# A change to a kernel

A Trainium2 kernel in raw Bass. Each change is traced through the code before it is run; then its result is given, and at the end why.

## The inputs

From the reference program:

~~~python
kernel_name = 'mk_gnn_preln_d2_gnn_r32_62fa8a'
~~~

The reference program's inputs, by name, type and shape:

~~~text
x: float32 [1250, 128]
src: int32 [20000]
dst: int32 [20000]
edge_attr_4: float32 [20000, 4]
L0_gnn_W: float32 [128, 128]
L0_gnn_b_W: float32 [128]
L0_gnn_a_src: float32 [128]
L0_gnn_a_dst: float32 [128]
L0_gnn_a_b: float32 [1]
L0_gnn_res_W: float32 [128, 128]
L0_gnn_res_b: float32 [128]
L0_gnn_Wi: float32 [384, 128]
L0_gnn_Wh_g: float32 [384, 128]
L0_gnn_bi: float32 [384]
L0_gnn_bh: float32 [384]
L1_gnn_W_edge: float32 [4, 128, 128]
L1_gnn_b_edge: float32 [4, 128]
L1_gnn_W_ih: float32 [384, 128]
L1_gnn_W_hh: float32 [384, 128]
L1_gnn_b_ih: float32 [384]
L1_gnn_b_hh: float32 [384]
~~~

## The kernel

This version passes the check below. Parts that the changes do not touch are left out, as marked.

~~~python
from contextlib import ExitStack
from collections import namedtuple
import numpy as np
import concourse.bass as bass
from concourse import mybir
ALU = mybir.AluOpType
ACT = mybir.ActivationFunctionType
AX = mybir.AxisListType
F32 = mybir.dt.float32
F16 = mybir.dt.float16
BF16 = mybir.dt.bfloat16
F8 = mybir.dt.float8e4
I32 = mybir.dt.int32
U16 = mybir.dt.uint16
P = 128
N = 1250
E = 20000
TYPES = 4
STEPS = 4
NT = -(-N // P)
NP = NT * P
LAST = N - (NT - 1) * P
ET = -(-E // P)
EFULL = E // P
EREST = E - EFULL * P
GROUP = 6
LANE_PARTS = 3
SIXTH = 10923
WIN = 64
NW = NP // WIN
ETP = -(-ET // GROUP) * GROUP
assert all((n * SIXTH) >> 16 == n // GROUP for n in range(2 * P))
SLOTS = NW * ETP
CELLS = NT * WIN
HALF = CELLS // 2
CH = 256
NCH = NP // CH
BASE = 16
SPLIT = 4096.0
UNIT = 512.0
LOW_NIBBLES = 0x0F0F
EARLY = 6
# ... lines 43 to 48 stand in the diff
def build(nc, x, src, dst, attr, W, b_W, a_src, a_dst, a_b, res_W, res_b, Wi, Wh_g, bi, bh,
          W_edge, b_edge, W_ih, W_hh, b_ih, b_hh, out):
    with ExitStack() as ctx:
        def sb(name, shape, dt):
            return ctx.enter_context(nc.sbuf_tensor(name, shape, dt))
# ... lines 54 to 57 left out
        def sems(tag, names):
            return namedtuple("Semaphores", names)(*(sem(tag + n) for n in names.split()))
        ident = sb("ident", [P, P], F32)
        diff = sb("diff", [P, P], F32)
        ones = sb("ones", [P, P], F32)
        iota = sb("iota", [P, CELLS], F16)
# ... lines 64 to 68 left out
        pick = sb("pick", [P, TYPES, TYPES], F16)
# ... lines 70 to 75 stand in the diff
        def carve(shape, dt, size):
            lo, n = used[0], size * int(np.prod(shape))
# ... lines 78 to 98 left out
        aS = carve([2, CH], F32, 4)
# ... lines 100 to 115 left out
        table = sb("table", [1, 3, NW], I32)
        fields = sb("fields", [P, 3, ETP], F32)
# ... lines 118 to 129 stand in the diff
            "p (a i n b) -> p a i n b", a=2, i=NT, b=2)
# ... lines 131 to 158 stand in the diff
        var_e = sb("var_e", [P, NT], F32)
# ... lines 160 to 167 stand in the diff
            "p (u l) -> p u l", u=GROUP)
        total = sb("total", [P, 2], F32)
        verdict = sb("verdict", [1, 2], F32)
        general = sb("general", [1, 1], I32)
        wn = sb("wn", [P, NWT, P], F32)
        wT = sb("wT", [P, NWT, P], F32)
        brow = sb("brow", [NB, P], F32)
        bcol = sb("bcol", [P, NB], F32)
# ... lines 176 to 178 left out
        big = ps("big", [P, 4, 512])
        small = ps("small", [P, 4, 512])
        psA, psB, psC, psD = (small[:, q] for q in range(4))
# ... lines 182 to 193 stand in the diff
        F = sems("f_", "ps out")
        V = sems("v_", "total total_ps verdict general")
        Z = sems("z_", "weights cells slot pair window counts sums kept biased zero nodes nodes_sb taken")
        block = ctx.enter_context(nc.Block())
        def fwin(f):
            return f.rearrange("p (i d) -> p i d", i=NT)
        def there(n):
            return not isinstance(n, int) or 0 <= n < NT
        def later(n, k=1):
            return not isinstance(n, int) or n >= k
# ... lines 204 to 207 left out
        def slow_tile(s, J, t):
            return NT + (s * NT + J) * TYPES + t
# ... lines 210 to 216 stand in the diff
            sp.wait_ge(C.pads, 4)
# ... lines 218 to 239 left out
        def _(pool):
# ... lines 241 to 250 left out
            g.iota(row_down[:], pattern=[[-P, 2]], base=2 * P, channel_multiplier=-1, **kw).then_inc(C.iota, 1)
            g.iota(iota[:], pattern=[[1, CELLS]], base=0, channel_multiplier=0, **kw).then_inc(C.iota, 1)
            g.memset(one_row[:], 1.0).then_inc(C.const, 1)
# ... lines 254 to 261 stand in the diff
                g.memset(pick[:, t, t:t + 1], UNIT).then_inc(C.const, 1)
            def window_cells(j, half):
                if later(j, 2):
# ... lines 265 to 307 stand in the diff
                    last = g.tensor_tensor(cell_w[:, half], fields[:, 2],
                                           base_w[:, bass.ds(2 * J + half, 1)].to_broadcast([P, ETP]), ALU.subtract)
                last.then_inc(Z.cells, 1)
            pool.wait_ge(V.general, 1)
            flag = pool.value_load(general[0:1, 0:1], min_val=0, max_val=1)
# ... lines 313 to 320 stand in the diff
                    with pool.Fori(0, NT) as J:
                        with pool.Fori(0, TYPES) as t:
                            slow_cells(slow_tile(s, J, t), J)
        @block.scalar
        def _(act):
# ... lines 326 to 343 left out
            def layernorm_relu(r, tiles=range(NT)):
                act.wait_ge(S0.norm, r + 1)
                for i in tiles:
                    last = a.activation(hn[:, i], xn[:, i], ACT.Relu, bias=nmr[:, i:i + 1],
                                        scale=rstd[:, i:i + 1])
                last.then_inc(S0.hn, 1)
            def evac(J, half):
                act.wait_ge(K.window, 2 * J + half + 1)
                if J > 0:
                    act.wait_ge(K.digits, J)
                o = packed[:].rearrange("p (i d) -> p i d", i=NT)[:, :, half * WIN:(half + 1) * WIN]
# ... lines 355 to 413 stand in the diff
                       ).then_inc(S0.w_sb, 1)
            act.wait_ge(S0.w_T, 1)
            a.copy(wT[:, 0:2], psD[:, 0:2 * P].rearrange("p (m o) -> p m o", o=P)).then_inc(S0.w_sb, 1)
            a.copy(bcol[:], psD[:, 2 * P:2 * P + NB]).then_inc(S0.bias_sb, 1)
            layernorm_relu(0)
            act.wait_ge(S0.h_T, 1)
            a.copy(hT[:], smallf[:, 0:NP]).then_inc(S0.h_sb, 1)
# ... lines 421 to 459 stand in the diff
                if not first:
# ... lines 461 to 463 left out
                a.activation(hnb[:, q], bank_n[:, CH:2 * CH], ACT.Identity, bias=gb[:, layer, 3:4],
                             scale=0.5).then_inc(G.rz, 1)
            def cell_new(g, q, first=False):
                act.wait_ge(G.vv, g + 1)
# ... lines 468 to 475 stand in the diff
                    cell_new(c, c % 2, c < 2)
            def slow_counts(n):
                act.wait_ge(Z.window, 2 * n + 3)
                o = count32.rearrange("p (i d) -> p i d", i=NT)
                for half in range(2):
                    last = a.copy(o[:, :, half * WIN:(half + 1) * WIN].rearrange("p (b i) d -> p b i d", b=2),
                                  big[:, 2 * half:2 * half + 2, 0:HALF].rearrange("p b (i d) -> p b i d", d=WIN))
                last.then_inc(Z.counts, 1)
# ... lines 484 to 503 stand in the diff
                a.activation(h16[0][:, tiles, 0], hn[:, tiles], ACT.Copy, scale=SPLIT).then_inc(T.init, 1)
            act.wait_ge(X.hT_ps, 1)
# ... lines 506 to 552 left out
        def _(dve):
            v = nc.vector
            n = [0]
            def link(ins):
                n[0] += 1
                ins.then_inc(S0.chain, 1)
# ... lines 559 to 564 stand in the diff
            link(v.tensor_scalar(tmp_i[:, 1], dst_r, WIN - 1, None, ALU.bitwise_and))
# ... lines 566 to 591 left out
            v.scalar_tensor_tensor(fields_r[:, 1], notb[:, 2], float(BASE ** 3 - BASE ** 2), fields_r[:, 1],
                                   ALU.mult, ALU.add).then_inc(S0.rows, 1)
# ... lines 594 to 600 stand in the diff
            link(v.tensor_tensor(rg_f[:, 1], up, rg_f[:, 0], ALU.subtract))
            link(v.tensor_scalar(rg_i[:, 0], rg_f[:, 1], GROUP - 1.0, float(SIXTH), ALU.add, ALU.mult))
# ... lines 603 to 648 left out
            def read_digits(n):
                dve.wait_ge(K.evac, 2 * n + 2)
                pk = packed[:].rearrange("p (i d) -> p i d", i=NT)
                v.tensor_scalar(nibbles[:, 0, :, n * P:(n + 1) * P], pk, LOW_NIBBLES, None, ALU.bitwise_and)
# ... lines 653 to 681 stand in the diff
                v.scalar_tensor_tensor(lmax_col[:], logit_col[:], SLOPE, logit_col[:], ALU.mult,
# ... lines 683 to 733 stand in the diff
                    dve.wait_ge(G.vv, g)
                v.scalar_tensor_tensor(uu, rz[:, q, 0], 1.0, hnb[:, q], ALU.add, ALU.mult).then_inc(G.uu, 1)
# ... lines 736 to 740 left out
            def cell_back(c, g, q):
# ... lines 742 to 745 left out
                v.scalar_tensor_tensor(ee, rz[:, q, 1], 1.0, dd, ALU.add, ALU.mult).then_inc(G.ee, 1)
                dve.wait_ge(G.ee, g + 1)
# ... lines 748 to 773 stand in the diff
                    if c > 1:
                        layer_sum(c - 2)
                cell_back(NCH - 1, NCH - 1, (NCH - 1) % 2)
                layer_sum(NCH - 2)
                layer_sum(NCH - 1)
            def slow_hots(n, kind):
                dve.wait_ge(Z.cells, n + 1)
                dve.sem_inc(Z.taken, 1)
                for half in range(2):
                    with dve.Fori(0, ETP // GROUP) as k:
                        for u in range(GROUP):
# ... lines 785 to 788 left out
                            v.tensor_scalar(lane_slot[:, u], iota[:, 0:P],
                                            fields[:, 0, bass.ds(GROUP * k + u, 1)], None,
                                            ALU.is_equal).then_inc(Z.pair, 1)
            dve.wait_ge(V.general, 1)
# ... lines 793 to 801 stand in the diff
                v.memset(by_type[:, TYPES * ETP:], 1.0).then_inc(Z.weights, 1)
# ... lines 803 to 821 stand in the diff
            last.then_inc(S0.stats, 1)
# ... lines 823 to 886 left out
        def _(pe):
# ... lines 888 to 903 left out
            def spans():
                for lo in range(0, NP, 512):
                    yield lo, min(NP, lo + 512)
# ... lines 907 to 920 left out
            for lo, hi in spans():
                last = mm(smallf[:, lo:hi], wT[:, W_GAT], hT[:, lo:hi], start=True, stop=True)
            last.then_inc(S0.WhT_ps, 1)
# ... lines 924 to 932 stand in the diff
            def window(j, half, tiles_of):
                if later(j, 2):
                    pe.wait_ge(K.evac, j - 1)
                for b in range(2):
                    mm(big[:, 2 * half + b, 0:HALF], zero16[:, 0:P], zero16[:], start=True, stop=False,
                       skip_group_check=True)
                first, tiles, ahead = tiles_of
                with pe.Fori(0, tiles, GROUP) as k:
# ... lines 941 to 943 left out
                    for u in range(0, GROUP, 2):
# ... lines 945 to 951 left out
                        last.then_inc(K.slot, 2)
                for b in range(2):
# ... lines 954 to 1003 stand in the diff
                for m in range(4):
# ... lines 1005 to 1032 stand in the diff
                bank_rz, bank_n = cell_banks(layer, q)
                r, z, nx, nh = bank_rz[:, 0:CH], bank_rz[:, CH:2 * CH], bank_n[:, 0:CH], bank_n[:, CH:2 * CH]
# ... lines 1035 to 1044 left out
                mm(z, wT[:, wx + 1], aS[:, q], start=False, stop=True, **kw).then_inc(G.gates, 1)
# ... lines 1046 to 1075 stand in the diff
                        nodes_turn(c - 2)
                nodes_turn(NCH - 2)
                nodes_turn(NCH - 1)
            def slow_window(n):
                for half in range(2):
                    pe.wait_ge(Z.counts, n + 1)
                    for b in range(2):
                        mm(big[:, 2 * half + b, 0:HALF], zero16[:, 0:P], zero16[:], start=True, stop=False,
                           skip_group_check=True)
                    with pe.Fori(0, ETP // GROUP) as k:
                        for u in range(GROUP):
# ... lines 1087 to 1091 left out
                            last.then_inc(Z.slot, 1)
                    for b in range(2):
# ... lines 1094 to 1099 stand in the diff
                aggregate(NT - 1)
                pe.wait_ge(S0.w_sb, 5)
                pe.sem_inc(Z.slot, GROUP)
                pe.sem_inc(Z.window, 1)
                pe.sem_inc(Z.counts, 1)
# ... lines 1105 to 1121 stand in the diff
            pe.wait_ge(G.vv, NCH)
# ... lines 1123 to 1260 left out
~~~

## The check

Each version is built for the chip and then run in the instruction-level simulator with its race detector on. The run must end, and the outputs must be finite and agree with the reference within bounds. A version can fail by a data race, a semaphore race, a deadlock, NaN or inf, wrong values, a read of memory that it has not written, or a refusal by the build. The simulator fills memory that was never written with NaN and refuses most reads of bytes that still belong to an earlier tile. The race detector takes semaphore waits and drains, with what follows from them, as order. Queue order serves between TensorE's matmuls and transposes, except in the row-tile case below; on another engine it does not order a compute instruction's write after an earlier compute instruction's read, whatever the distance. It also counts as data races, when nothing orders them, two engines on one PSUM bank and 32-partition quadrant, reads included; two matmuls from different row tiles of one tiling mode into one bank and quadrant; and two Pool instructions in which different Q7 cores both read or both write the same 16 partitions, the cores being counted from each operand's start partition. A wait on an engine's compute instruction covers its earlier compute instructions. Most reads of SBUF or PSUM bytes last written under another tensor's name are refused, padding included.

## Change 1, to the kernel above

~~~diff
--- before.py
+++ after.py
@@ -43,6 +43,7 @@
 SLOPE = 0.2
 EPS = 1e-5
 FAR = 1e30
+LOWEST = -1e20
 PAD_DST = 1 << 13
 W_GAT, W_RES, W_GI, W_GH, W_EDGE, W_IH, W_HH, NWT = 0, 1, 2, 5, 8, 12, 15, 18
 B_W, A_SRC, A_DST, B_RES, B_GI, B_GH, B_IH, B_HH, B_EDGE, NB = 0, 1, 2, 3, 4, 7, 10, 13, 16, 20
@@ -70,6 +71,8 @@
         eps = sb("eps", [P, NT], F32)
         power = sb("power", [P, NT], F32)
         few = sb("few", [P, 1], F32)
+        ident16 = sb("ident16", [P, P], F16)
+        a_rows = sb("a_rows", [P, P], F32)
         far = sb("far", [P, 1], F32)
         store = sb("store", [P, ETP * P], BF16)
         used = [0]
@@ -118,12 +121,11 @@
         cell_w = sb("cell_w", [P, 2, ETP], F32)
         cell_hot = sb("cell_hot", [P, GROUP, CELLS], BF16)
         packed = sb("packed", [P, NT * P], U16)
-        wide = sb("wide", [P, 2 * NT * P], F32)
+        wide = sb("wide", [P, NT * P + (TYPES + 1) * ETP], F32)
         pair_sum = sb("pair_sum", [P, NT * P], U16)
-        halves = wide[:, 0:NT * P].bitcast(U16).rearrange("p (u n) -> p u n", u=2)
-        count = sb("count", [P, 3, NT * P], F16)
+        count = sb("count", [P, NT * P], F32)
         count_sum = sb("count_sum", [P, NT], F32)
-        excess = wide[:, NT * P:NT * P + NT * P // 2].bitcast(BF16)
+        excess = sb("excess", [P, NT * P], BF16)
         excess_sum = sb("excess_sum", [P, NT], F32)
         nibbles = sb("nibbles", [P, 2, NT, NP], U16)
         A8 = nibbles[:].rearrange("p a i n -> p (a i n)").bitcast(F8).rearrange(
@@ -131,28 +133,24 @@
         deg = sb("deg", [TYPES, NP], F32)
         absent = sb("absent", [P, NT * P], F32)
         masked = absent
-        top = sb("top", [P, P], F32)
+        s_rows = sb("s_rows", [P, NT * P], F32)
         top_col = sb("top_col", [P, 1], F32)
         logit_col = sb("logit_col", [P, 1], F32)
         lmax_col = sb("lmax_col", [P, 1], F32)
         shift_col = sb("shift_col", [P, 2], F32)
-        diag = sb("diag", [P, 2, P], F32)
         exp_a = sb("exp_a", [P, NT * P], F32)
         exp_b = sb("exp_b", [P, NT * P], F32)
-        denom = sb("denom", [P, P], F32)
-        denom_r = sb("denom_r", [P, P], F32)
-        s_src = sb("s_src", [P, NT], F32)
-        s_neg = sb("s_neg", [P, NT], F32)
-        s_neg2 = sb("s_neg2", [P, NT], F32)
+        denom = sb("denom", [P, 1], F32)
+        denom_r = sb("denom_r", [P, 1], F32)
         s_dst = sb("s_dst", [P, NT], F32)
         ab_col = sb("ab_col", [P, 1], F32)
         xn = sb("xn", [P, NT, P], F32)
         hn = sb("hn", [P, NT, P], F32)
         hT = sb("hT", [P, NP], F32)
         WhT = sb("WhT", [P, NP], F32)
-        Wh = sb("Wh", [P, NT, P], F32)
-        attnT = sb("attnT", [P, NP], F32)
-        prob = WhT
+        Wh = sb("Wh", [P, NT, P + 1], F32)
+        attn = sb("attn", [P, NT, P], F32)
+        probT = WhT
         biasT = WhT
         stats = sb("stats", [P, NT, 6], F32)
         mv = sb("mv", [P, NT, 2], F32)
@@ -160,8 +158,8 @@
         rstd = sb("rstd", [P, NT], F32)
         nmr = sb("nmr", [P, NT], F32)
         count32 = wide[:, 0:NT * P]
-        assert 2 * NT * P >= NT * P + (TYPES + 1) * ETP
         by_type = wide[:, NT * P:NT * P + (TYPES + 1) * ETP]
+        pair_f8 = pair_sum[:].bitcast(F8).rearrange("p (i d b) -> p i d b", i=NT, b=2)
         spare = nibbles[:].rearrange("p a i n -> p (a i n)")
         sums = spare[:, 0:2 * TYPES * NP].bitcast(F32).rearrange("p (t n) -> p t n", t=TYPES)
         lane_slot = spare[:, 2 * TYPES * NP:2 * TYPES * NP + GROUP * P].bitcast(BF16).rearrange(
@@ -182,12 +180,12 @@
         smallf = small[:].rearrange("p b c -> p (b c)")
         bigf = big[:].rearrange("p b c -> p (b c)")
         L = sems("ld_", "attr src dst x w0 w1 w2 w3 w4 w5 w6 bias ab bedge out")
-        C = sems("c_", "iota pads const ident pool0 free")
+        C = sems("c_", "iota pads const ident ident16 pool0 free")
         S0 = sems("s0_", "chain rows ranks ranks_T best best_T table fields_T fields "
                   "w_T w_sb bias_sb hn stats var rstd norm lanes "
-                  "h_T h_sb WhT_ps WhT Wh_T Wh s_ps s_cols bias2_ps bias2")
-        K = sems("k_", "cellw taken pair slot window evac digits psum_ count excess absent masked top topT colmax "
-                 "logit lmax shift diag shiftrow gaps gap exps probs agg denom recip attn conv deg degsb counted")
+                  "h_T h_sb WhT_ps WhT Wh_T Wh a_rows s_ps s_rows s_dst bias2_ps bias2")
+        K = sems("k_", "cellw taken pair slot window evac digits conv countT absent counted excess rowmax logit "
+                 "lmax shift exps larger probs probT probsb agg denom recip attn deg degsb")
         G = sems("g_", "B_ps B_sb a_ps aS gates rz uu vv n dd ee h turn")
         T = sems("t_", "ps hi lo init init_lo")
         X = sems("x_", "ps sum stats hT_ps hT")
@@ -210,7 +208,13 @@
         def slow_edges(n, half, k, u):
             return (n * 2 + half) * ETP + k * GROUP + u
         def cell_banks(layer, q):
-            return (big[:, 2], big[:, 3]) if layer == 0 and q == 0 else (psC, psD)
+            if layer == 1:
+                return psC, psD
+            return ((big[:, 2], big[:, 3]), (psB, psC))[q]
+        def nodes_bank(c):
+            return psA[:, c % 2 * CH:(c % 2 + 1) * CH]
+        def degree_bank(n):
+            return big[0:TYPES, 2 + n // 4 % 2]
         @block.sync
         def _(sp):
             rest = EFULL - P
@@ -254,8 +258,9 @@
             g.memset(zero16[:], 0.0).then_inc(C.const, 1)
             g.memset(eps[:], EPS).then_inc(C.const, 1)
             g.memset(power[:], -0.5).then_inc(C.const, 1)
-            g.memset(few[:], 1.0 - TYPES * (BASE - 1)).then_inc(C.const, 1)
+            g.memset(few[:], 1.0 - BASE).then_inc(C.const, 1)
             g.memset(ones[:], 1.0).then_inc(C.const, 1)
+            g.memset(Wh[:, :, P:P + 1], 1.0).then_inc(C.const, 1)
             g.memset(pick[:], 0.0).then_inc(C.pool0, 1)
             pool.wait_ge(C.pool0, 1)
             for t in range(TYPES):
@@ -265,43 +270,15 @@
                     pool.wait_ge(K.window, j - 1)
                 g.tensor_tensor(cell_w[:, half], fields[:, 2],
                                 base_w[:, bass.ds(j, 1)].to_broadcast([P, ETP]), ALU.subtract).then_inc(K.cellw, 1)
-            def probabilities(n, counts):
-                pool.wait_ge(K.exps, n + 1)
-                if later(n):
-                    pool.wait_ge(K.agg, n)
-                g.tensor_tensor(prob[:], exp_a[:], counts, ALU.mult).then_inc(K.probs, 1)
-            def mask_scores(n):
-                pool.wait_ge(K.absent, n + 1)
-                g.tensor_tensor(fwin(masked[:]), s_src[:].unsqueeze(2).to_broadcast([P, NT, P]),
-                                fwin(absent[:]), ALU.subtract).then_inc(K.masked, 1)
             def norm_scale(r):
                 pool.wait_ge(S0.stats, r + 1)
                 g.tensor_tensor(var_e[:], mv[:, :, 1], eps[:], ALU.add).then_inc(S0.var, 1)
                 pool.wait_ge(S0.var, r + 1)
                 g.tensor_tensor(rstd[:], var_e[:], power[:], ALU.pow).then_inc(S0.rstd, 1)
-            def turn(J, r):
-                if there(J):
-                    window_cells(2 * J + 1, 1)
-                if there(J - 2):
-                    mask_scores(J - 2)
-                if there(J + 1):
-                    window_cells(2 * J + 2, 0)
-                if there(J - 3):
-                    probabilities(J - 3, count[:, r])
             norm_scale(0)
             pool.wait_ge(S0.fields, 2)
-            window_cells(0, 0)
-            for J in range(2):
-                turn(J, J)
-            pool.wait_ge(S0.s_cols, 3)
-            for J in range(2, 4):
-                turn(J, J % 3)
-            loops = (NT - 5) // 3
-            with pool.Fori(0, loops) as k:
-                for u in range(3):
-                    turn(3 * k + 4 + u, (1 + u) % 3)
-            for J in range(4 + 3 * loops, NT + 3):
-                turn(J, J % 3)
+            for j in range(NW):
+                window_cells(j, j % 2)
             def slow_cells(n, J):
                 pool.wait_ge(Z.window, 2 * n + 1)
                 for half in range(2):
@@ -313,8 +290,6 @@
             with pool.If(flag):
                 with pool.Fori(0, NT) as J:
                     slow_cells(J, J)
-                    mask_scores(NT + J)
-                    probabilities(NT + J, count32)
             norm_scale(1)
             with pool.If(flag):
                 with pool.Fori(0, STEPS) as s:
@@ -355,59 +330,54 @@
                 a.copy(o.rearrange("p (b i) d -> p b i d", b=2),
                        big[:, 2 * half:2 * half + 2, 0:HALF].rearrange("p b (i d) -> p b i d", d=WIN)
                        ).then_inc(K.evac, 1)
-            def count_all(n):
+            def absences(n):
+                act.wait_ge(K.countT, n + 1)
+                if later(n):
+                    act.wait_ge(K.exps, n)
+                a.activation(absent[:], smallf[:, 0:NP], ACT.Relu, bias=far[:, 0:1], scale=-FAR).then_inc(K.absent, 1)
+            def counts_out(n, total=None):
+                if later(n):
+                    act.wait_ge(K.probs, n)
+                a.activation(count[:], smallf[:, 0:NP], ACT.Copy, accum_out=total).then_inc(K.counted, 1)
+            def excesses(n):
+                act.wait_ge(K.counted, n + 1)
                 if n > 0:
                     act.wait_ge(K.excess, n)
-                a.activation(excess, count[:, n % 3], ACT.Copy,
-                             accum_out=count_sum[:, n:n + 1]).then_inc(K.counted, 1)
-            def absences(n, counts):
-                if later(n):
-                    act.wait_ge(K.top, n)
-                a.activation(absent[:], counts, ACT.Relu, bias=far[:, 0:1], scale=-FAR).then_inc(K.absent, 1)
-            def excesses(n):
-                act.wait_ge(K.counted, n + 1)
-                a.activation(excess, count[:, n % 3], ACT.Relu, bias=few[:, 0:1],
+                a.activation(excess[:], count[:], ACT.Relu, bias=few[:, 0:1],
                              accum_out=excess_sum[:, n:n + 1]).then_inc(K.excess, 1)
-            def diagonals(n):
+            def exponentials(n):
                 act.wait_ge(K.shift, n + 1)
                 if later(n):
-                    act.wait_ge(K.shiftrow, n)
-                a.activation(diag[:, 0], ident[:], ACT.Copy, scale=shift_col[:, 0:1])
-                a.activation(diag[:, 1], ident[:], ACT.Copy, scale=shift_col[:, 1:2]).then_inc(K.diag, 1)
-            def gaps(n):
-                act.wait_ge(K.shiftrow, n + 1)
+                    act.wait_ge(K.probT, n)
+                a.activation(exp_a[:], masked[:], ACT.Exp, bias=shift_col[:, 0:1])
+                a.activation(exp_b[:], masked[:], ACT.Exp, bias=shift_col[:, 1:2], scale=SLOPE).then_inc(K.exps, 1)
+            def probs_out(n):
+                act.wait_ge(K.probT, n + 1)
                 if later(n):
-                    act.wait_ge(K.probs, n)
-                    act.wait_ge(K.gap, n)
-                for i in range(NT):
-                    a.activation(exp_a[:, i * P:(i + 1) * P], psA[:, 0:P], ACT.Relu,
-                                 bias=s_neg[:, i:i + 1], scale=-1.0)
-                    last = a.activation(exp_b[:, i * P:(i + 1) * P], psA[:, P:2 * P], ACT.Relu,
-                                        bias=s_neg2[:, i:i + 1], scale=-1.0)
-                last.then_inc(K.gaps, 1)
-            def exponential(n):
-                act.wait_ge(K.gap, n + 1)
-                a.activation(exp_a[:], exp_a[:], ACT.Exp, scale=-1.0).then_inc(K.exps, 1)
-            def degrees(n):
-                act.wait_ge(K.deg, n + 1)
-                a.copy(deg[:, bass.ts(n, P)], psD[0:TYPES, 0:P]).then_inc(K.degsb, 1)
+                    act.wait_ge(K.agg, n)
+                a.copy(probT[:], smallf[:, 0:NP]).then_inc(K.probsb, 1)
+            def attn_out(n, J):
+                act.wait_ge(K.recip, n + 1)
+                a.activation(attn[:, bass.ds(J, 1)].rearrange("p a d -> p (a d)"), psD[:, 0:P], ACT.Copy,
+                             scale=denom_r[:, 0:1]).then_inc(K.attn, 1)
+            def degrees(lo, hi):
+                act.wait_ge(K.deg, hi)
+                a.copy(deg[:, lo * P:hi * P], degree_bank(lo)[:, 0:(hi - lo) * P]).then_inc(K.degsb, 1)
             def turn(J):
                 if there(J - 1):
                     evac(J - 1, 1)
+                if there(J - 3):
+                    probs_out(J - 3)
+                if there(J - 4):
+                    attn_out(J - 4, J - 4)
                 if there(J - 2):
-                    degrees(J - 2)
-                    act.wait_ge(K.count, J - 1)
-                    absences(J - 2, count[:, (J - 2) % 3])
-                if there(J - 3):
-                    gaps(J - 3)
+                    exponentials(J - 2)
                 if there(J):
                     evac(J, 0)
-                if there(J - 3):
-                    exponential(J - 3)
-                if there(J - 2):
-                    count_all(J - 2)
-                    excesses(J - 2)
-                    diagonals(J - 2)
+                if there(J - 1):
+                    absences(J - 1)
+                    counts_out(J - 1, count_sum[:, J - 1:J])
+                    excesses(J - 1)
             def weights(k):
                 act.wait_ge(S0.w_T, 2 + k)
                 a.copy(wT[:, 2 + 4 * k:6 + 4 * k], big[:, k % 2].rearrange("p (m o) -> p m o", o=P)
@@ -421,39 +391,25 @@
             act.wait_ge(S0.WhT_ps, 1)
             act.wait_ge(S0.bias_sb, 1)
             a.activation(WhT[:], smallf[:, 0:NP], ACT.Identity, bias=bcol[:, B_W:B_W + 1]).then_inc(S0.WhT, 1)
+            act.wait_ge(C.const, 7 + TYPES)
+            a.activation(a_rows[:], ones[:], ACT.Copy, scale=bcol[:, A_SRC:A_SRC + 1]).then_inc(S0.a_rows, 1)
             act.wait_ge(S0.s_ps, 1)
             act.wait_ge(L.ab, 16)
-            sc = psD[:, 0:2 * NT].rearrange("p (i c) -> p i c", c=2)
-            a.activation(s_src[:], sc[:, :, 0], ACT.Copy).then_inc(S0.s_cols, 1)
-            a.activation(s_neg[:], sc[:, :, 0], ACT.Copy, scale=-1.0)
-            a.activation(s_neg2[:], sc[:, :, 0], ACT.Copy, scale=-SLOPE).then_inc(S0.s_cols, 1)
-            a.activation(s_dst[:], sc[:, :, 1], ACT.Identity, bias=ab_col[:, 0:1]).then_inc(S0.s_cols, 1)
+            a.copy(s_rows[:], smallf[:, 0:NP]).then_inc(S0.s_rows, 1)
+            a.activation(s_dst[:], psD[:, 0:NT], ACT.Identity, bias=ab_col[:, 0:1]).then_inc(S0.s_dst, 1)
             act.wait_ge(S0.Wh_T, 1)
-            a.copy(Wh[:], smallf[:, 0:NP].rearrange("p (i o) -> p i o", o=P)).then_inc(S0.Wh, 1)
-            for J in range(NT):
+            a.copy(Wh[:, :, 0:P], smallf[:, 0:NP].rearrange("p (i o) -> p i o", o=P)).then_inc(S0.Wh, 1)
+            for J in range(NT + 1):
                 turn(J)
-            evac(NT - 1, 1)
-            act.wait_ge(K.count, NT - 1)
-            absences(NT - 2, count[:, (NT - 2) % 3])
-            gaps(NT - 3)
-            exponential(NT - 3)
-            diagonals(NT - 2)
-            degrees(NT - 2)
-            act.wait_ge(K.count, NT)
-            absences(NT - 1, count[:, (NT - 1) % 3])
-            count_all(NT - 2)
-            excesses(NT - 2)
-            gaps(NT - 2)
             weights(0)
             weights(1)
-            exponential(NT - 2)
-            diagonals(NT - 1)
-            count_all(NT - 1)
-            excesses(NT - 1)
+            degrees(0, 4)
+            turn(NT + 1)
             weights(2)
             weights(3)
-            gaps(NT - 1)
-            degrees(NT - 1)
+            degrees(4, 8)
+            turn(NT + 2)
+            degrees(8, 10)
             def cell_gates(layer, g, q, first=False):
                 bank_rz, bank_n = cell_banks(layer, q)
                 act.wait_ge(G.gates, g + 1)
@@ -468,8 +424,9 @@
                 if not first:
                     act.wait_ge(G.h, g - 1)
                 a.activation(nn[:, q], vv[:, q], ACT.Tanh).then_inc(G.n, 1)
-            def first_cells():
+            def first_cells(after_first):
                 cell_gates(0, 0, 0, True)
+                after_first()
                 for c in range(NCH):
                     if c + 1 < NCH:
                         cell_gates(0, c + 1, (c + 1) % 2, c == 0)
@@ -484,20 +441,18 @@
             act.wait_ge(V.general, 1)
             flag = act.value_load(general[0:1, 0:1], min_val=0, max_val=1)
             with act.If(flag):
-                exponential(NT - 1)
+                attn_out(NT - 1, NT - 1)
                 act.wait_ge(Z.weights, 1)
                 with act.Fori(0, NT) as J:
-                    act.wait_ge(K.probs, NT + J)
                     slow_counts(J)
-                    act.wait_ge(Z.counts, J + 2)
-                    absences(NT + J, count32)
-                    diagonals(NT + J)
-                    gaps(NT + J)
-                    exponential(NT + J)
-                first_cells()
+                    absences(NT + J)
+                    counts_out(NT + J)
+                    exponentials(NT + J)
+                    probs_out(NT + J)
+                    attn_out(NT + J, J)
+                first_cells(lambda: None)
             with act.If(1 - flag):
-                exponential(NT - 1)
-                first_cells()
+                first_cells(lambda: attn_out(NT - 1, NT - 1))
             for k, tiles in enumerate((slice(0, EARLY), slice(EARLY, NT))):
                 layernorm_relu(1, range(tiles.start, tiles.stop))
                 act.wait_ge(S0.hn, 2 + k)
@@ -559,6 +514,7 @@
                 dve.wait_ge(S0.chain, n[0])
             dve.wait_ge(C.iota, 6)
             v.tensor_scalar(ident[:], diff[:], 0.0, None, ALU.is_equal).then_inc(C.ident, 1)
+            v.tensor_scalar(ident16[:], diff[:], 0.0, UNIT, ALU.is_equal, ALU.mult).then_inc(C.ident16, 1)
             v.memset(far[:], FAR).then_inc(C.free, 1)
             dve.wait_ge(L.dst, 48)
             v.tensor_scalar(tmp_i[:, 0], dst_r, 6, None, ALU.logical_shift_right)
@@ -594,7 +550,7 @@
             dve.wait_ge(S0.ranks_T, 1)
             v.tensor_reduce(best40[:], psA[0:2 * NW, 0:2 * P], AX.X, ALU.max).then_inc(S0.best, 1)
             dve.wait_ge(S0.best_T, 1)
-            dve.wait_ge(C.const, 6 + TYPES)
+            dve.wait_ge(C.const, 7 + TYPES)
             up, down = psB[0:1, 0:NW], psB[0:1, NW:2 * NW]
             link(v.tensor_scalar(rg_f[:, 1], down, -1.0, 2.0 * P, ALU.mult, ALU.add))
             link(v.tensor_tensor(rg_f[:, 0], rg_f[:, 1], up, ALU.min))
@@ -653,29 +609,15 @@
                 v.tensor_scalar(nibbles[:, 1, :, n * P:(n + 1) * P], pk, 4, LOW_NIBBLES,
                                 ALU.logical_shift_right, ALU.bitwise_and).then_inc(K.digits, 1)
                 dve.wait_ge(K.digits, n + 1)
+                if later(n):
+                    dve.wait_ge(K.countT, n)
                 v.tensor_tensor(pair_sum[:].rearrange("p (i d) -> p i d", i=NT), nibbles[:, 0, :, n * P:(n + 1) * P],
                                 nibbles[:, 1, :, n * P:(n + 1) * P], ALU.add).then_inc(K.conv, 1)
-                dve.wait_ge(K.conv, n + 1)
-                v.tensor_scalar(halves[:, 0], pair_sum[:], 255, None, ALU.bitwise_and)
-                v.tensor_scalar(halves[:, 1], pair_sum[:], 8, None, ALU.logical_shift_right).then_inc(K.psum_, 1)
-                dve.wait_ge(K.psum_, n + 1)
-                if later(n, 3):
-                    dve.wait_ge(K.probs, n - 2)
-                    dve.wait_ge(K.excess, n - 2)
-                v.tensor_tensor(count[:, n % 3], halves[:, 0], halves[:, 1], ALU.add).then_inc(K.count, 1)
-            def gap(n):
-                dve.wait_ge(K.gaps, n + 1)
-                v.tensor_tensor(exp_a[:], exp_a[:], exp_b[:], ALU.min).then_inc(K.gap, 1)
-            def source_max(n):
-                dve.wait_ge(K.masked, n + 1)
-                if later(n):
-                    dve.wait_ge(K.topT, n)
-                v.tensor_reduce(top[:], masked[:].rearrange("p (i d) -> p d i", i=NT), AX.X,
-                                ALU.max).then_inc(K.top, 1)
-            def shifts(n, J):
-                dve.wait_ge(K.topT, n + 1)
-                v.tensor_reduce(top_col[:], psC[:, 0:P], AX.X, ALU.max).then_inc(K.colmax, 1)
-                dve.wait_ge(K.colmax, n + 1)
+            def row_max(n, J):
+                dve.wait_ge(K.absent, n + 1)
+                v.tensor_tensor_reduce(masked[:], s_rows[:], absent[:], 1.0, LOWEST, ALU.subtract, ALU.max,
+                                       top_col[:, 0:1]).then_inc(K.rowmax, 1)
+                dve.wait_ge(K.rowmax, n + 1)
                 sd = s_dst[:, bass.ds(J, 1)]
                 v.tensor_tensor(logit_col[:], top_col[:], sd, ALU.add).then_inc(K.logit, 1)
                 dve.wait_ge(K.logit, n + 1)
@@ -683,51 +625,52 @@
                                        ALU.max).then_inc(K.lmax, 1)
                 dve.wait_ge(K.lmax, n + 1)
                 if later(n):
-                    dve.wait_ge(K.diag, n)
+                    dve.wait_ge(K.exps, n)
                 v.tensor_tensor(shift_col[:, 0:1], sd, lmax_col[:], ALU.subtract)
                 v.scalar_tensor_tensor(shift_col[:, 1:2], sd, SLOPE, lmax_col[:], ALU.mult,
                                        ALU.subtract).then_inc(K.shift, 1)
-            def normalise(n, J):
+            def weigh(n):
+                dve.wait_ge(K.exps, n + 1)
+                v.tensor_tensor(exp_a[:], exp_a[:], exp_b[:], ALU.max).then_inc(K.larger, 1)
+                dve.wait_ge(K.larger, n + 1)
+                dve.wait_ge(K.counted, n + 1)
+                v.tensor_tensor(exp_a[:], exp_a[:], count[:], ALU.mult).then_inc(K.probs, 1)
+            def reciprocals(n):
                 dve.wait_ge(K.agg, n + 1)
-                v.tensor_scalar(denom[:], psB[:, P:2 * P], 1e-30, None, ALU.max).then_inc(K.denom, 1)
+                v.tensor_scalar(denom[:], psD[:, P:P + 1], 1e-30, None, ALU.max).then_inc(K.denom, 1)
                 dve.wait_ge(K.denom, n + 1)
+                if later(n):
+                    dve.wait_ge(K.attn, n)
                 v.reciprocal(denom_r[:], denom[:]).then_inc(K.recip, 1)
-                dve.wait_ge(K.recip, n + 1)
-                v.tensor_tensor(attnT[:, bass.ts(J, P)], psB[:, 0:P], denom_r[:], ALU.mult).then_inc(K.attn, 1)
             def turn(J):
                 if there(J):
                     one_hots(2 * J, 0, ranges[2 * J])
                 if there(J - 1):
                     read_digits(J - 1)
-                if J >= NT and there(J - 2):
-                    source_max(J - 2)
-                if there(J - 3):
-                    gap(J - 3)
-                if J < NT and there(J - 2):
-                    source_max(J - 2)
                 for j in (2 * J + 1, 2 * J + 2):
                     if j < NW:
                         ranges[j] = edge_tiles(dve, j)
-                if J >= NT and there(J - 2):
-                    shifts(J - 2, J - 2)
+                if there(J - 2):
+                    weigh(J - 2)
                 if there(J):
                     one_hots(2 * J + 1, 1, ranges[2 * J + 1])
-                if there(J - 4):
-                    normalise(J - 4, J - 4)
-                if J < NT and there(J - 2):
-                    shifts(J - 2, J - 2)
+                if there(J - 1):
+                    row_max(J - 1, J - 1)
+                if there(J - 3):
+                    reciprocals(J - 3)
             ranges = {0: edge_tiles(dve, 0)}
-            for J in range(NT + 2):
+            for J in range(NT + 1):
                 turn(J)
             dve.wait_ge(K.counted, NT)
             dve.wait_ge(K.excess, NT)
             v.tensor_reduce(total[:, 0:1], count_sum[:], AX.X, ALU.add)
             v.tensor_reduce(total[:, 1:2], excess_sum[:], AX.X, ALU.add).then_inc(V.total, 1)
             dve.wait_ge(V.total_ps, 1)
-            v.tensor_scalar(verdict[:, 0:1], psC[0:1, 2 * P:2 * P + 1], float(E), None, ALU.not_equal)
-            v.tensor_scalar(verdict[:, 1:2], psC[0:1, 2 * P + 1:2 * P + 2], 0.0, None, ALU.is_gt).then_inc(V.verdict, 1)
+            v.tensor_scalar(verdict[:, 0:1], psD[0:1, 2 * P:2 * P + 1], float(E), None, ALU.not_equal)
+            v.tensor_scalar(verdict[:, 1:2], psD[0:1, 2 * P + 1:2 * P + 2], 0.0, None, ALU.is_gt).then_inc(V.verdict, 1)
             dve.wait_ge(V.verdict, 1)
             v.tensor_tensor(general[:], verdict[:, 0:1], verdict[:, 1:2], ALU.max).then_inc(V.general, 1)
+            turn(NT + 1)
             def cell_front(layer, g, q, first=False):
                 dve.wait_ge(G.rz, g + 1)
                 if later(g):
@@ -748,26 +691,24 @@
                 v.scalar_tensor_tensor(hT[:, cs], ee, 0.5, nn[:, q], ALU.mult, ALU.add).then_inc(G.h, 1)
             def attention_in(c):
                 dve.wait_ge(G.a_ps, c + 1)
-                dve.wait_ge(K.attn, CH // P * (c + 1))
                 if c >= 2:
                     dve.wait_ge(G.gates, c - 1)
-                v.scalar_tensor_tensor(aS[:, c % 2], big[:, c % 2, 0:CH], bcol[:, B_RES:B_RES + 1],
-                                       attnT[:, c * CH:(c + 1) * CH], ALU.add, ALU.add).then_inc(G.aS, 1)
+                v.tensor_scalar(aS[:, c % 2], big[:, c % 2, 0:CH], bcol[:, B_RES:B_RES + 1], None,
+                                ALU.add).then_inc(G.aS, 1)
             def layer_sum(c):
                 dve.wait_ge(X.ps, c + 1)
                 v.tensor_tensor(xn[:, 2 * c:2 * c + 2], xn[:, 2 * c:2 * c + 2],
-                                (psA, psB)[c % 2][:, 0:CH].rearrange("p (i d) -> p i d", d=P),
-                                ALU.add).then_inc(X.sum, 1)
+                                nodes_bank(c).rearrange("p (i d) -> p i d", d=P), ALU.add).then_inc(X.sum, 1)
                 dve.wait_ge(X.sum, c + 1)
                 for i in (2 * c, 2 * c + 1):
                     last = v.bn_stats(stats[:, i], xn[:, i])
                 last.then_inc(X.stats, 1)
-            def first_cells(before_last):
+            def first_cells(after_first):
                 for c in range(NCH):
                     cell_front(0, c, c % 2, c < 2)
+                    if c == 0:
+                        after_first()
                     if c + 2 < NCH:
-                        if c + 2 == NCH - 1:
-                            before_last()
                         attention_in(c + 2)
                     if c > 0:
                         cell_back(c - 1, c - 1, (c - 1) % 2)
@@ -793,9 +734,7 @@
             flag = dve.value_load(general[0:1, 0:1], min_val=0, max_val=1)
             with dve.If(flag):
                 turn(NT + 2)
-                turn(NT + 3)
                 dve.wait_ge(K.deg, NT)
-                dve.wait_ge(K.psum_, NT)
                 for t in range(TYPES):
                     v.tensor_scalar(by_type[:, t * ETP:(t + 1) * ETP], fields[:, 1], float(BASE ** t), None,
                                     ALU.is_equal)
@@ -803,19 +742,16 @@
                 dve.wait_ge(Z.weights, 1)
                 with dve.Fori(0, NT) as J:
                     slow_hots(J, TYPES)
-                    source_max(NT + J)
-                    shifts(NT + J, J)
-                    gap(NT + J)
-                    normalise(NT + J, J)
-                dve.wait_ge(K.attn, 2 * NT)
+                    row_max(NT + J, J)
+                    weigh(NT + J)
+                    reciprocals(NT + J)
                 attention_in(0)
                 attention_in(1)
                 first_cells(lambda: None)
             with dve.If(1 - flag):
                 attention_in(0)
                 attention_in(1)
-                turn(NT + 2)
-                first_cells(lambda: turn(NT + 3))
+                first_cells(lambda: turn(NT + 2))
             dve.wait_ge(X.stats, NCH)
             for i in range(NT):
                 last = v.bn_aggr(mv[:, i], stats[:, i])
@@ -924,9 +860,13 @@
             pe.wait_ge(S0.WhT, 1)
             pe.wait_ge(S0.bias_sb, 1)
             for i in range(NT):
-                last = mm(psD[:, 2 * i:2 * i + 2], WhT[:, i * P:(i + 1) * P], bcol[:, A_SRC:A_DST + 1],
-                          start=True, stop=True)
+                mm(psD[:, i:i + 1], WhT[:, i * P:(i + 1) * P], bcol[:, A_DST:A_DST + 1], start=True, stop=True,
+                   skip_group_check=True)
+            pe.wait_ge(S0.a_rows, 1)
+            for lo, hi in spans():
+                last = mm(smallf[:, lo:hi], a_rows[:], WhT[:, lo:hi], start=True, stop=True)
             last.then_inc(S0.s_ps, 1)
+            pe.wait_ge(S0.s_rows, 1)
             for i in range(NT):
                 last = t_.transpose(smallf[:, i * P:(i + 1) * P], WhT[:, i * P:(i + 1) * P], ident[:])
             last.then_inc(S0.Wh_T, 1)
@@ -954,50 +894,50 @@
                     last = mm(big[:, 2 * half + b, 0:HALF], zero16[:, 0:P], zero16[:], start=False, stop=True,
                               skip_group_check=True)
                 last.then_inc(K.window, 1)
+            def count_turn(n):
+                pe.wait_ge(K.conv, n + 1)
+                if n >= 2:
+                    pe.wait_ge(K.probsb, n - 1)
+                for i in range(NT):
+                    for b in range(2):
+                        last = mm(smallf[:, i * P:(i + 1) * P], pair_f8[:, i, :, b], ident16[:], start=(b == 0),
+                                  stop=(b == 1), skip_group_check=True)
+                last.then_inc(K.countT, 1)
+            def prob_turn(n, counted):
+                pe.wait_ge(K.probs, n + 1)
+                pe.wait_ge(K.absent, counted)
+                pe.wait_ge(K.counted, counted)
+                for i in range(NT):
+                    last = t_.transpose(smallf[:, i * P:(i + 1) * P], exp_a[:, i * P:(i + 1) * P], ident[:])
+                last.then_inc(K.probT, 1)
             def aggregate(n):
-                pe.wait_ge(K.probs, n + 1)
+                pe.wait_ge(K.probsb, n + 1)
                 if later(n):
                     pe.wait_ge(K.attn, n)
                 for i in range(NT):
-                    mm(psB[:, 0:P], Wh[:, i], prob[:, i * P:(i + 1) * P], start=(i == 0), stop=(i == NT - 1),
-                       skip_group_check=True)
-                for i in range(NT):
-                    last = mm(psB[:, P:2 * P], ones[:], prob[:, i * P:(i + 1) * P], start=(i == 0),
+                    last = mm(psD[:, 0:P + 1], probT[:, i * P:(i + 1) * P], Wh[:, i], start=(i == 0),
                               stop=(i == NT - 1), skip_group_check=True)
                 last.then_inc(K.agg, 1)
-            def top_turn(n):
-                pe.wait_ge(K.top, n + 1)
-                if later(n):
-                    pe.wait_ge(K.colmax, n)
-                t_.transpose(psC[:, 0:P], top[:], ident[:]).then_inc(K.topT, 1)
-            def shift_rows(n):
-                pe.wait_ge(K.diag, n + 1)
-                if later(n):
-                    pe.wait_ge(K.gaps, n)
-                mm(psA[:, 0:2 * P], ones[:], diag[:].rearrange("p c n -> p (c n)"), start=True, stop=True,
-                   skip_group_check=True).then_inc(K.shiftrow, 1)
-            def degrees(n):
-                pe.wait_ge(K.conv, n + 1)
-                if n > 0:
-                    pe.wait_ge(K.degsb, n)
-                for k in range(TYPES * NT):
-                    t, i = k // NT, k % NT
-                    last = mm(psD[0:TYPES, 0:P], pick[:, t], A8[:, t % 2, i, bass.ts(n, P), t // 2],
-                              start=(k == 0), stop=(k == TYPES * NT - 1), skip_group_check=True)
-                last.then_inc(K.deg, 1)
+            def degrees(lo, hi):
+                pe.wait_ge(K.degsb, lo // 8)
+                for n in range(lo, hi):
+                    for k in range(TYPES * NT):
+                        t, i = k // NT, k % NT
+                        last = mm(degree_bank(n)[:, n % 4 * P:(n % 4 + 1) * P], pick[:, t],
+                                  A8[:, t % 2, i, n * P:(n + 1) * P, t // 2],
+                                  start=(k == 0), stop=(k == TYPES * NT - 1), skip_group_check=True)
+                    last.then_inc(K.deg, 1)
             def turn(J):
-                if there(J - 2):
-                    degrees(J - 2)
-                if there(J - 3):
-                    shift_rows(J - 3)
                 if there(J):
                     window(2 * J, 0, edge_tiles(pe, 2 * J))
-                if there(J - 4):
-                    aggregate(J - 4)
+                if there(J - 1):
+                    count_turn(J - 1)
+                if there(J - 3):
+                    aggregate(J - 3)
                 if there(J):
                     window(2 * J + 1, 1, edge_tiles(pe, 2 * J + 1))
                 if there(J - 2):
-                    top_turn(J - 2)
+                    prob_turn(J - 2, min(J, NT))
             def weights(k):
                 if k >= 2:
                     pe.wait_ge(S0.w_sb, k)
@@ -1005,28 +945,31 @@
                     last = t_.transpose(big[:, k % 2, m * P:(m + 1) * P], wn[:, 2 + 4 * k + m], ident[:])
                 last.then_inc(S0.w_T, 1)
             pe.wait_ge(S0.lanes, LANE_PARTS)
-            pe.wait_ge(C.const, 6 + TYPES)
+            pe.wait_ge(C.const, 7 + TYPES)
             pe.wait_ge(S0.Wh, 1)
-            pe.wait_ge(S0.s_cols, 3)
+            pe.wait_ge(S0.s_dst, 1)
+            pe.wait_ge(C.ident16, 1)
             pe.sem_inc(K.slot, GROUP)
-            for J in range(NT + 1):
+            for J in range(NT):
                 turn(J)
             pe.wait_ge(K.evac, NW)
             for s in (L.w2, L.w3, L.w4, L.w5, L.w6):
                 pe.wait_ge(s, 16)
             weights(0)
             weights(1)
-            shift_rows(NT - 2)
+            count_turn(NT - 1)
             aggregate(NT - 3)
-            top_turn(NT - 1)
-            shift_rows(NT - 1)
+            degrees(0, 4)
+            prob_turn(NT - 2, NT)
             weights(2)
             weights(3)
+            degrees(4, 8)
             aggregate(NT - 2)
             pe.wait_ge(V.total, 1)
-            mm(psC[:, 2 * P:2 * P + 2], ones[:], total[:], start=True, stop=True,
+            mm(psD[:, 2 * P:2 * P + 2], ones[:], total[:], start=True, stop=True,
                skip_group_check=True).then_inc(V.total_ps, 1)
-            degrees(NT - 1)
+            prob_turn(NT - 1, NT)
+            degrees(8, 10)
             def gates(layer, c, g, q, back=0):
                 wx, wh = ((W_GI, W_GH), (W_IH, W_HH))[layer]
                 h = hT[:, c * CH:(c + 1) * CH]
@@ -1046,30 +989,30 @@
             def residual(c):
                 if c >= 2:
                     pe.wait_ge(G.aS, c - 1)
-                mm(big[:, c % 2, 0:CH], wT[:, W_RES], hT[:, c * CH:(c + 1) * CH], start=True,
-                   stop=True).then_inc(G.a_ps, 1)
+                pe.wait_ge(K.attn, CH // P * (c + 1))
+                mm(big[:, c % 2, 0:CH], wT[:, W_RES], hT[:, c * CH:(c + 1) * CH], start=True, stop=False,
+                   skip_group_check=True)
+                for i in range(2):
+                    last = mm(big[:, c % 2, i * P:(i + 1) * P], attn[:, 2 * c + i], ident[:], start=False, stop=(i == 1),
+                              skip_group_check=True)
+                last.then_inc(G.a_ps, 1)
             def nodes_turn(c):
                 pe.wait_ge(G.h, c + 1)
-                if c == 0:
-                    pe.wait_ge(K.gaps, NT)
-                if c == 1:
-                    pe.wait_ge(K.attn, NT)
                 if c >= 2:
                     pe.wait_ge(X.sum, c - 1)
                 for i in range(2):
-                    last = t_.transpose((psA, psB)[c % 2][:, i * P:(i + 1) * P],
+                    last = t_.transpose(nodes_bank(c)[:, i * P:(i + 1) * P],
                                         hT[:, c * CH + i * P:c * CH + (i + 1) * P], ident[:])
                 last.then_inc(X.ps, 1)
-            def first_cells(after_second):
+            def first_cells(after_first):
                 residual(0)
                 residual(1)
+                pe.wait_ge(K.degsb, 3)
+                pe.wait_ge(K.probsb, NT)
                 for c in range(NCH):
-                    if c == 1:
-                        pe.wait_ge(K.colmax, NT)
-                        pe.wait_ge(K.degsb, NT)
                     gates(0, c, c, c % 2, back=2 * (c >= 2))
-                    if c == 1:
-                        after_second()
+                    if c == 0:
+                        after_first()
                     if c + 2 < NCH:
                         residual(c + 2)
                     if c >= 2:
@@ -1094,6 +1037,12 @@
                         last = mm(big[:, 2 * half + b, 0:HALF], zero16[:, 0:P], zero16[:], start=False,
                                   stop=True, skip_group_check=True)
                     last.then_inc(Z.window, 1)
+            def slow_count_turn(n, J):
+                pe.wait_ge(Z.counts, J + 2)
+                pe.wait_ge(K.probsb, n)
+                for i in range(NT):
+                    last = t_.transpose(smallf[:, i * P:(i + 1) * P], count32[:, i * P:(i + 1) * P], ident[:])
+                last.then_inc(K.countT, 1)
             pe.wait_ge(V.general, 1)
             flag = pe.value_load(general[0:1, 0:1], min_val=0, max_val=1)
             with pe.If(flag):
@@ -1105,17 +1054,14 @@
                 pe.sem_inc(Z.biased, 1)
                 with pe.Fori(0, NT) as J:
                     slow_window(J)
-                    top_turn(NT + J)
-                    shift_rows(NT + J)
+                    slow_count_turn(NT + J, J)
+                    prob_turn(NT + J, NT + J + 1)
                     aggregate(NT + J)
-                pe.wait_ge(K.gaps, 2 * NT)
-                pe.wait_ge(K.colmax, 2 * NT)
                 pe.wait_ge(K.attn, 2 * NT)
                 first_cells(lambda: None)
             with pe.If(1 - flag):
                 pe.wait_ge(S0.w_sb, 5)
                 first_cells(lambda: aggregate(NT - 1))
-            pe.wait_ge(K.gaps, NT)
             pe.wait_ge(L.bedge, 16)
             pe.wait_ge(G.aS, NCH)
             pe.wait_ge(G.rz, NCH)
~~~

### Trace

1. Diff in order.
 - Constants and SBUF: `LOWEST`, `ident16`, `a_rows`, `s_rows`, `attn` and `probT` (over `WhT`) appear. `Wh` gains column P, `count` becomes one F32 buffer, `wide` shrinks, `excess` gets its own bytes, `pair_f8` views `pair_sum` as F8.
 - Semaphores: `ident16`, `a_rows`, `s_rows`, `s_dst`, `countT`, `rowmax`, `larger`, `probT`, `probsb` come in; the gap, diagonal and top ones go.
 - `cell_banks`: layer 0 uses big 2/3 for q=0 and psB/psC for q=1. `nodes_bank(c)` is a half of psA; `degree_bank` is big 2 or 3.
 - Pool: of the work in `turn`, only window cells remain; `few` becomes 1-BASE; one memset of `Wh` is added.
 - ACT: counts and absences read smallf; exponentials, `probs_out`, `attn_out` and batched degrees follow.
 - DVE: `row_max`, `weigh`, `reciprocals`; `layer_sum` reads `nodes_bank`.
 - PE: `count_turn`, `prob_turn`, aggregation into psD, residual adds `attn`, `nodes_turn` writes psA halves; slow path rewritten.

2. Set-up. NT=10, NP=1280, NCH=5. smallf[:, 0:1280] fills psA, psB and half of psC; psD is apart. `C.const` gains one increment, and its waits move from 6+TYPES to 7+TYPES on DVE, PE and ACT, so the count matches. Column P of `Wh` is written by Pool before that count. `a_rows` waits for it and, earlier in the ACT stream, for `bias_sb`.

3. WhT and smallf at the start. The `s_rows` matmuls follow `S0.WhT`; the transposes follow `pe.wait_ge(S0.s_rows, 1)`; the first `count_turn` follows `pe.wait_ge(S0.Wh, 1)`. `probT` overwrites WhT only after `K.probT`, behind those transposes on PE. That order holds.

4. Can `count_turn(1)` overwrite smallf while ACT still reads counts(0)? It has no probsb wait (n<2). It waits K.conv >= 2. DVE's `read_digits(1)` waits K.evac >= 4, which is `evac(1, 1)` in ACT turn 2, after `counts_out(0)` in turn 1. A wait on that instruction covers the earlier ones, so this is closed. For n=5, `pe.wait_ge(K.probsb, n - 1)` covers `probs_out(3)`, the previous use of smallf, and `prob_turn(3, 5)` comes later and waits for absent and counted 5.

5. Arithmetic. Are F8 codes of pair sums linear? Codes 0 to 15 decode to k/512, and UNIT 512 restores k; code 17 decodes to 18. Any byte above 15 decodes to at least 16, so `excess` with bias -15 turns positive and the general path is taken. With no excess the codes are linear. `tensor_tensor_reduce` has equal F32 SBUF shapes; its exact signature is not settled by the lines, and nothing printed contradicts it.

6. psD. `aggregate(n)` waits K.attn >= n. ACT's `attn_out` waits K.recip, which follows DVE's read of `psD[:, P:P + 1]`, so ACT and DVE are ordered. The total matmul into psD[256:258] comes after `aggregate(8)`, which waited K.attn >= 8, so `attn_out(7)` is done. DVE reads the verdict, and only then runs `turn(NT + 1)` with `reciprocals(8)`; `attn_out(8)` follows that. No overlap remains there.

7. Degrees. `degrees(0, 4)` uses big 2 and `degrees(4, 8)` big 3; `degrees(8, 10)` waits degsb >= 1, which frees big 2. Layer-0 gates wait degsb >= 3 and probsb >= 10. Big 2/3 and psA to psC are then free. That removes the old K.colmax and K.gaps waits safely.

8. Tail liveness. ACT `turn(10)` needs countT 10, from PE `count_turn(9)` after weights(0) and (1), which the ACT does not block. ACT `turn(11)` needs probT 9, from `prob_turn(8, 10)`, which waits counted 10, given in ACT `turn(10)`. DVE V.total needs counted 10; PE then gives total_ps. In the fast path `aggregate(9)` comes after gates 0, DVE's `turn(12)` after `cell_front(0)`, `attn_out(9)` after the first `cell_gates`; residual(4) alone needs K.attn 10. No cycle appears.

9. psA in the node turns. `nodes_bank(c)` is `psA[:, c % 2 * CH:(c % 2 + 1) * CH]`: c=0, 2, 4 take columns 0 to 255, and 1, 3 take 256 to 511. Both halves are one 2 KiB bank. The old code alternated psA and psB, where `pe.wait_ge(X.sum, c - 1)` protects the buffer of two turns ago. Does anything now hold `nodes_turn(c)` behind `layer_sum(c-1)`?
 - Last trip, where both neighbours are printed: PE runs `nodes_turn(NCH - 2)` then `nodes_turn(NCH - 1)`. `nodes_turn(4)` waits G.h >= 5 and X.sum >= 3. X.sum 3 is `layer_sum(2)`.
 - DVE runs `cell_back(NCH - 1, ...)`, which gives G.h 5, and only then `layer_sum(NCH - 2)`, whose `v.tensor_tensor` reads psA[256:512] and then raises X.sum to 4.
 - So PE may write psA[0:256] on all 128 partitions while DVE reads psA[256:512]. The G.h increment comes before that read, so it orders nothing after it.

10. Middle trip. `nodes_turn(1)` waits G.h >= 2 and has no X.sum wait. DVE raises G.h to 2 in `cell_back(1)`, then `layer_sum(0)` reads psA[0:256], X.ps already being 1 or soon so. The lines of `gates` are partly left out; a wait there could order this pair, but it could not order step 9's pair, as no gates stand between those two turns. The slow path calls the same `first_cells`.

11. Does disjointness of halves excuse it? The Trainium skill's page on PSUM says two engines collide on the same bank and 32-partition quadrant even at disjoint columns, with reads counted. The check counts this as a data race too.

12. Remaining places. Residual keeps one accumulation group per bank (big 0 or 1) and waits G.aS before reuse. The layer-0 q=1 gates in psB/psC do not touch psA. Layer 1 keeps psC/psD.

13. Forecast: the unordered pair in psA, TensorE transposes of `nodes_turn(c)` against DVE's `layer_sum(c-1)`, is certain for c=4 on the printed lines and likely earlier. Nothing met before it fails in the trace, so a PSUM bank race is expected.

Verdict before the run: it fails with a data race (chance of passing: 5 in 100).

### Result

The version failed with a data race.

~~~text
PsumBankConflict: PSUM bank conflict (core 0): PE WRITE(small) and the earlier DVE READ(small) both use PSUM bank 4, partitions 0-31, and nothing orders them: the earlier instruction is DVE instruction #432 and engine PE is only synchronized with DVE instructions through #431.
Prior Instruction I-3951 : DVE TensorTensor wait:S[x_ps]>=1 out=[dt.float32@xn_set:[[1280, 128], [1, 256]]] in=[dt.float32@xn_set:[[1280, 128], [1, 256]], dt.float32@small_set:[[2048, 128], [1, 256]]] op=AluOpType.add  update:S[x_sum]++1
Current Instruction I-8364 :  PE Matmult wait:S[g_h]>=2 out=[dt.float32@small_set+256:[[2048, 128], [1, 128]]] in=[dt.float32@ident_set:[[128, 128], [1, 128]], dt.float32@hT_set+256:[[1280, 128], [1, 128]]] start_tensor_calc=True stop_tensor_calc=True is_transpose=True tile_size=(128, 128) tile_position=(0, 0) 
~~~

## Trying a fix

Step 10 names the pair, and steps 9 and 11 the reason: PE's write to `small_set+256` after `S[g_h]>=2` is `nodes_turn(1)`, and DVE #432 is `layer_sum(0)`. One bank needs `X.sum >= c` from the second turn on; that mends every later turn too.

~~~diff
--- before.py
+++ after.py
@@ -999,6 +999,6 @@
             def nodes_turn(c):
                 pe.wait_ge(G.h, c + 1)
-                if c >= 2:
-                    pe.wait_ge(X.sum, c - 1)
+                if c >= 1:
+                    pe.wait_ge(X.sum, c)
                 for i in range(2):
                     last = t_.transpose(nodes_bank(c)[:, i * P:(i + 1) * P],
~~~

Each `nodes_turn(c)` now starts after `layer_sum(c - 1)` has read psA. The new risk is a deadlock, but `layer_sum(c - 1)` needs only `X.ps >= c`, raised by the preceding node turn, and gates and residuals that PE issues earlier, so no cycle appears. A later fault that this message hid, in the left-out final layer or in the values, remains possible; the printed waits there look sufficient, so passing is likely. Chance of passing: 82 in 100.

The patched version passed the check.

The pass confirms that `X.sum >= c` orders the named pair without a deadlock; it was not run on a chip. The patch cures the fault, giving up overlap of a node turn with the preceding read. The forecast's "needs only" is inexact: DVE's printed `G.rz` wait also needs ACT, which writes `nn` as well. The argument also rests on left-out lines of `gates` and `cell_back`, whose waits were not traced.

## Why change 1 failed

The deciding rule, in the check and on the Trainium skill's PSUM page, is that two engines may not touch one bank and quadrant at once, even at disjoint columns. Before the change, `(psA, psB)[c % 2]` kept neighbouring turns in different banks, so a wait covering the turn two back was enough.

On a chip, an overlap in time would raise status 1004, and the reader would mostly get wrong data.

The trace in hindsight. Step 9 decided it, with step 11's bank rule. It worked the c=4 pair, where the run stopped at the c=1 pair that step 10 held possible but left to the omitted lines of `gates`. The result settles that doubt: nothing there orders them.

Step 4 is false in "`prob_turn(3, 5)` comes later": that call ends PE turn 5, before `count_turn(5)` in turn 6, and the later one is `prob_turn(4, 6)`. The step's conclusion stands, as `prob_turn(3, 5)` waits for counted 5 before `count_turn(5)` writes. Step 2 is also inexact for ACT: its `act.wait_ge(C.const, 7 + TYPES)` is a new line, and only the waits on DVE and PE move from 6+TYPES; the count still matches.

Step 7 covers the layer-0 gates but not the general path. There `slow_window` also writes big 2, which ACT's `degrees(8, 10)` reads after `weights(3)` and `turn(NT + 2)`. The printed waits on `S0.w_sb` 5 and `K.probsb` do not cover that read; whether a left-out line does is open.

Step 5's open signature of `tensor_tensor_reduce` is settled as far as the build, which accepted it. No second fault was named by a run.

To carry over. When a change moves alternating PSUM buffers into one bank, on the same 32-partition quadrants, check that something orders each engine's access after the other engine's read or write of the neighbouring buffer too, and not only of the same buffer.
